# A change to a kernel

A Trainium2 kernel in raw Bass. Each change is traced through the code before it is run; then its result is given, and at the end why.

## The inputs

From the reference program:

~~~python
kernel_name = 'mk_audio_tower_d1_tok_audfeat768_r4_da238d'
~~~

The reference program's inputs, by name, type and shape:

~~~text
x: float32 [64, 256, 192]
L0_tok_W_w: float32 [192, 192]
L0_tok_W_b: float32 [192]
L0_tok_b: float32 [192]
L0_tok_V_w: float32 [1, 192]
L0_tok_V_b: float32 [1]
L0_tok_P_w: float32 [192, 192]
L0_tok_P_b: float32 [192]
L0_attn_basis_w: float32 [64, 192]
L0_attn_core: float32 [64, 64]
L0_attn_head_residual: float32 [12, 64, 64]
L0_attn_value_w: float32 [192, 192]
L0_attn_value_b: float32 [192]
L0_ffn_gate_weight: float32 [8, 192]
L0_ffn_gate_bias: float32 [8]
L0_ffn_w1: float32 [8, 128, 192]
L0_ffn_w2: float32 [8, 192, 128]
L0_ffn_w3: float32 [8, 128, 192]
L0_ffn_sw1: float32 [128, 192]
L0_ffn_sw2: float32 [192, 128]
L0_ffn_sw3: float32 [128, 192]
~~~

## The kernel

This version passes the check below. Parts that the changes do not touch are left out, as marked.

~~~python
import numpy as np
import concourse.bass as bass
from concourse import mybir
from contextlib import ExitStack
F32 = mybir.dt.float32
F16 = mybir.dt.float16
I32 = mybir.dt.int32
ALU = mybir.AluOpType
ACT = mybir.ActivationFunctionType
AX = mybir.AxisListType
B, S, D = 64, 256, 192
PL, STRIDE = 4, 2
P = (S - PL) // STRIDE + 1
NH, R = 12, 64
HD = D // NH
HV = HD + 1
U = 4
NU = NH // U
UW = U * P
NP = NH // 2
QW = NP * P
E, TOPK, G = 8, 2, 4
I = 128
NE = E + 1
CUT = D + 1 - 128
SHIFT = 2.0 ** 15
TB = 4
NG = B // TB
LAST = B + 14
KT = D // 2
LAG = 4
RING = 3
HEADS_MADE, ATTN_SPLIT, HEADS_SPLIT = 0, 2, 3
W1_MAX, W3_MAX, W2_MAX, FFN_MAX, FFN_SCALES = 1, 2, 3, 4, 5
HI_SPLITS = {6: ("w2",), 7: (("w1", 0),), 8: (("w1", 1), ("w1", 2)), 9: (("w3", 0),),
             10: (("w3", 1),), 11: (("w3", 2),)}
LO_SPLITS = {7: "w2", 8: ("w1", 0), 9: ("w1", 1), 10: ("w3", 0), 11: ("w3", 1)}
def on(n):
    return 0 <= n < B
def upto(n):
    return min(n, B - 1) + 1
def is_number(it, which):
    return isinstance(it, int) and it == which
def walk(step):
    for it in range(LAST):
        step(it)
def windows(x):
    return bass.AP(tensor=x.tensor, offset=0, ap=[[S * D, B], [STRIDE * D, P + 1], [1, PL * D]])
def audio_tower(nc, x, x_t, w_tok, b_tok, v_tok, vb_tok, p_tok, attn_w, attn_vb, core, head_res,
                gate_w, gate_b, w1, w3, w2, eye, out):
    with ExitStack() as ctx:
        def sb(name, shape, dt=F32):
            return ctx.enter_context(nc.sbuf_tensor(name, shape, dt))
        def bank(name, n=1):
            return ctx.enter_context(nc.psum_tensor(name, [128, n * 512], F32))
        def sem(name):
            return ctx.enter_context(nc.semaphore(name))
# ... lines 58 to 62 left out
        gate_bias = sb("gate_bias", [128, E])
        eye_s = sb("eye_s", [128, 128])
        eye16 = sb("eye16", [128, 128], F16)
        AW = 128 + D
# ... lines 67 to 83 left out
        NSC = 7
# ... lines 85 to 97 left out
        dot = sb("dot", [128, 2, D])
        score = sb("score", [128, 2, PL])
        win_top = sb("win_top", [P, 2, 1])
        win_e = sb("win_e", [P, 2, PL])
# ... lines 102 to 120 left out
        lat_d = sb("lat_d", [128, 2, 2 * P], F16)
        q_pair = sb("q_pair", [128, 2, QW], F16)
        q_lows = sb("q_lows", [128, 2, QW], F16)
        vals = sb("vals", [P, 2, NH, HV])
        q_a = sb("q_a", [128, RING, NH * P], F16)
        attn_raw = q_a[:].rearrange("p a n -> p (a n)").bitcast(F32)[:, 0:3 * AW].rearrange("p (a n) -> p a n", a=3)
        q_b = sb("q_b", [128, RING, NH * P], F16)
        row_max = sb("row_max", [P, 2, NH])
        max_hl = sb("max_hl", [P, 2, 128], F16)
        max_hlT = sb("max_hlT", [2 * NH, 2, P], F16)
        probs = stage[0:P, 0:4 * UW].rearrange("p (a n) -> p a n", a=4)
        ctxT = stage[:, 4 * UW:4 * UW + 2 * NU * P].rearrange("p (a n) -> p a n", a=2)
        recip = sb("recip", [P, NH])
        logits = sb("logits", [P, B, E])
        late = z2T_flat[:].bitcast(F32)
        FW = 3 * NE * I
        end = B * 3 * P // 2
        w1_raw, w3_raw = (late[:, end - m * FW:end - (m - 1) * FW].rearrange("p (a n) -> p a n", a=3) for m in (1, 2))
        w2_raw = late[:, end - 2 * FW - NE * D:end - 2 * FW].rearrange("p (e d) -> p e d", e=NE)
        ffn = {"w1": (W1, w1_raw, w1_hi, w1_lo), "w3": (W3, w3_raw, w3_hi, w3_lo)}
        choice = logits
        GW = TB * P
        over_a, over_b = (q[:].rearrange("p a n -> p (a n)") for q in (q_a, q_b))
        silu = over_a[:, 0:4 * GW].bitcast(F32).rearrange("p (a n) -> p a n", a=2)
        inner = over_b[:, 0:4 * GW].bitcast(F32).rearrange("p (a n) -> p a n", a=2)
        inner_hi = over_a[:, 4 * GW:6 * GW].rearrange("p (a n) -> p a n", a=2)
        inner_lo = over_b[:, 4 * GW:6 * GW].rearrange("p (a n) -> p a n", a=2)
        zd = q_pair[:].rearrange("p a n -> p (a n)").rearrange("p (r n) -> p r n", r=3)
        HALF = GW // 2
        sizes = (("sig", E), ("biased", E), ("masked", E), ("rank", E), ("cmp", E),
                 ("group", G), ("group_rank", G), ("group_cmp", G), ("norm", 1))
        room, at = {}, 0
        for name, width in sizes:
            room[name] = stage[0:P, at:at + B * width].rearrange("p (b e) -> p b e", e=width)
            at += B * width
        sig, biased, masked, rank, comp = (room[n] for n in ("sig", "biased", "masked", "rank", "cmp"))
        group, group_rank, group_cmp, norm = (room[n] for n in ("group", "group_rank", "group_cmp", "norm"))
        tok_bank, pool_bank, lat_bank, turn_bank = (bank(n) for n in ("tok_b", "pool_b", "lat_b_", "turn_b"))
        q_bank, max_bank, s_bank, ctx_bank = (bank(n) for n in ("q_bank", "max_b", "s_bank", "ctx_b"))
        banks = [tok_bank, pool_bank, lat_bank, s_bank, q_bank, max_bank, ctx_bank, turn_bank]
        att_ps = turn_bank[0:P, 0:NU * 128].rearrange("p (h d) -> p h d", d=32)
        lat16 = lat_bank[:, :].bitcast(F16)
        turn16 = turn_bank[:, :].bitcast(F16)
        s = {n: sem(n) for n in (
            "tok_params", "attn_params", "head_params", "w1_params", "w3_params", "w2_params",
            "amax_part", "amax_done", "prep", "consts", "tok_ready", "attn_ready", "heads_ready", "ffn_scaled",
            "ffn_hi", "ffn_lo", "zd_in0", "zd_in1", "zd_in2",
            "xT_in0", "xT_in1", "wins_in0", "wins_in1", "shifted0", "shifted1",
            "max_rows0", "max_rows1", "max_rows2", "spread0", "spread1", "spread2",
            "tok_psum", "pooledT_psum", "h_psum", "z1T_psum", "lat_psum",
            "val_psum", "q_psum", "max_psum", "s_psum", "ctx_psum", "maxT_psum", "att_psum",
            "z2T_psum", "logit_psum",
            "tanh_done", "win_exp", "pooledT_copied", "h_copied", "xn1", "z1T_copied", "lat_hi", "q_hi",
            "exp_done", "maxT_copied", "ctxT_copied", "xn2", "z2_hi", "z2T_copied",
            "score_done", "win_max_done", "win_z_done", "win_r_done", "stats1", "mv1", "lat_lo", "val_done",
            "q_lo", "max_done", "max_hi", "max_hl_done", "recip_done", "att_done", "res_done", "stats2", "mv2",
            "logits_copied",
            "prod_done", "half_done", "pooled_done", "vpe_done", "rstd_done", "shift1", "shift2",
            "z1_hi", "z1_done", "z2_done", "lat_copied",
            "gate_tanh", "gate_step", "ranks_started", "h1_psum", "h3_psum", "silu_done", "inner_done",
            "inner_hi_done", "inner_lo_done", "y_psum", "acc_done", "last_acc", "stored",
        )}
        block = ctx.enter_context(nc.Block())
        @block.sync
        def _(sp):
            for dst, src in ((w_tok_s[:], w_tok), (b_tok_s[96:128, :], b_tok), (v_tok_s[:], v_tok),
                             (vb_s[:], vb_tok), (p_tok_s[:], p_tok), (eye_s[:], eye)):
                sp.dma_start(dst, src).then_inc(s["tok_params"], 16)
            for dst, src in ((attn_raw, attn_w), (value_b[:], attn_vb), (gate_raw[:], gate_w),
                             (gate_bias[:], gate_b)):
                sp.dma_start(dst, src).then_inc(s["attn_params"], 16)
            sp.dma_start(head_raw, head_res).then_inc(s["head_params"], 16)
            sp.dma_start(core_raw, core).then_inc(s["head_params"], 16)
            def load_tokens(n):
                if on(n):
                    if n >= 2:
                        sp.wait_ge(s["tok_psum"], n - 1)
                    sp.dma_start(xT[0:KT, n % 2, :, :],
                                 x_t[n, :, :].rearrange("(t p) q -> p t q", t=2)
                                 ).then_inc(s[f"xT_in{n % 2}"], 16)
            def load_frames(n):
                if on(n):
                    if n >= 2:
                        sp.wait_ge(s["half_done"], n - 1)
                    sp.dma_start(wins[:, n % 2, :, :].rearrange("p l d -> p (l d)"),
                                 windows(x)[n, :, :]).then_inc(s[f"wins_in{n % 2}"], 16)
            def shift_scores(n):
                if on(n):
                    sp.wait_ge(s["score_done"], n + 1)
                    sp.dma_start(score[0:P, n % 2, 2:4], score[1:128, n % 2, 0:2]).then_inc(s[f"shifted{n % 2}"], 16)
            def spread_hi(n):
                if on(n):
                    sp.wait_ge(s["q_hi"], NU * (n + 1))
                    for r in (0, R):
                        for c in (0, 1):
                            sp.dma_start(q_a[r:r + R, n % RING, c * QW:(c + 1) * QW],
                                         q_pair[c * R:(c + 1) * R, n % 2, :]).then_inc(s[f"spread{n % RING}"], 16)
            def spread_lo(n):
                if on(n):
                    sp.wait_ge(s["q_lo"], NU * (n + 1))
                    for c in (0, 1):
                        sp.dma_start(q_b[0:R, n % RING, c * QW:(c + 1) * QW],
                                     q_lows[c * R:(c + 1) * R, n % 2, :]).then_inc(s[f"spread{n % RING}"], 16)
            def spread_max(n):
                if on(n):
                    sp.wait_ge(s["maxT_copied"], n + 1)
                    sp.dma_start(q_b[R:R + 2, n % RING, :].rearrange("r (h n) -> r h n", h=NH),
                                 max_hlT[:, n % 2, :]).then_inc(s[f"max_rows{n % RING}"], 16)
            def step(it):
                spread_lo(it - 12)
                spread_max(it - 12)
                load_frames(it - 6)
                load_tokens(it - 2)
                shift_scores(it - 5)
                spread_hi(it - 11)
                if is_number(it, W1_MAX - 1):
                    sp.dma_start(w1_raw, w1.rearrange("p (a n) -> p a n", a=3)).then_inc(s["w1_params"], 16)
                if is_number(it, W3_MAX - 1):
                    sp.dma_start(w3_raw, w3.rearrange("p (a n) -> p a n", a=3)).then_inc(s["w3_params"], 16)
                if is_number(it, W2_MAX - 1):
                    sp.dma_start(w2_raw, w2).then_inc(s["w2_params"], 16)
            walk(step)
            def copy_last_block(k):
                if k < 2 * NG:
                    g = k % NG
                    if k < NG:
                        sp.wait_ge(s["z2T_copied"], TB * (g + 1))
                    if k >= 3:
                        sp.wait_ge(s["h3_psum"], k - 2 if k < NG + 3 else NG + E * (k - NG - 2))
                    sp.dma_start(zd[R:128, k % 3, :].rearrange("p (b n) -> p b n", b=TB),
                                 z2T[0:R, TB * g:TB * g + TB, 1, :]).then_inc(s[f"zd_in{k % 3}"], 16)
            sp.wait_ge(s["q_hi"], NU * B)
            sp.wait_ge(s["max_done"], NU * B)
            for r in range(RING):
                sp.wait_ge(s[f"spread{r}"], 16 * 6 * ((B - 1 - r) // RING + 1))
            for k in range(NG + 3):
                copy_last_block(k)
            def store(first, count):
                for rows in (slice(0, 112), slice(112, P)):
                    sp.dma_start(out[first:first + count, rows, :].rearrange("b p d -> p b d"),
                                 res[rows, first:first + count, :]).then_inc(s["stored"], 16)
            for g in range(NG - 1):
                sp.wait_ge(s["acc_done"], E * (g + 1) + NG)
                store(TB * g, TB)
                copy_last_block(NG + 3 + g)
            for half_ in range(2):
                sp.wait_ge(s["last_acc"], half_ + 1)
                store(B - TB + 2 * half_, 2)
            sp.wait_ge(s["stored"], 2 * 16 * (NG + 1))
        @block.gpsimd
        def _(pool):
            for m, (place, value) in enumerate((
                    (xT[KT:KT + 1, :, 1, :], 1.0), (pooled[:, :, D:D + 1], 1.0), (vals[:, :, :, HD:HV], 1.0),
                    (q_b[R:128, :, :], 0.0), (lat_b[R:128, :, :], 0.0), (lat_b[R:R + 2, :, :], SHIFT),
                    (eps[:], 1e-5), (minus_half[:], -0.5), (lat_d[:], 0.0), (max_hl[:], 0.0), (mv[:], 1.0))):
# ... lines 276 to 301 left out
            def both(n):
                return 0 <= n < B + LAG
# ... lines 304 to 320 left out
            def first_shift(n):
                if on(n):
                    pool.wait_ge(s["rstd_done"], n + 1)
                    pool.tensor_scalar(shift[:, n % 2, 0:1], mv[:, n % 2, 0, 0:1], rstd[:, n % 2, 0:1], -1.0,
                                       ALU.mult, ALU.mult).then_inc(s["shift1"], 1)
            def second_shift(n):
                if LAG <= n < B + LAG:
                    pool.wait_ge(s["rstd_done"], n + 1)
                    pool.tensor_scalar(shift[:, n % 2, 1:2], mv[:, n % 2, 1, 0:1], rstd[:, n % 2, 1:2], -1.0,
                                       ALU.mult, ALU.mult).then_inc(s["shift2"], 1)
            def first_hi(n):
                if on(n):
                    pool.wait_ge(s["xn1"], n + 1)
                    if n >= 2:
                        pool.wait_ge(s["z1T_psum"], n - 1)
                    pool.tensor_copy(z1[:, n % 2, 0:D], xn1[:, n % 2, :]).then_inc(s["z1_hi"], 1)
            def first_lo(n):
                if on(n):
                    pool.wait_ge(s["z1_hi"], n + 1)
                    pool.tensor_tensor(z1[:, n % 2, D:2 * D], xn1[:, n % 2, :], z1[:, n % 2, 0:D],
                                       ALU.subtract).then_inc(s["z1_done"], 1)
            def latent_copy(n):
                if on(n):
                    pool.wait_ge(s["lat_hi"], n + 1)
                    pool.tensor_copy(lat_b[0:R, n % RING, :], lat_a[0:R, n % RING, :]).then_inc(s["lat_copied"], 1)
            def second_lo(n):
                if on(n):
                    pool.wait_ge(s["xn2"], n + 1)
                    pool.wait_ge(s["z2_hi"], n + 1)
                    pool.tensor_tensor(z2[:, n % 2, D:2 * D], xn2[:, n % 2, :], z2[:, n % 2, 0:D],
                                       ALU.subtract).then_inc(s["z2_done"], 1)
# ... lines 352 to 359 left out
            def step(it):
                second_lo(it - 13)
                variance(it - 8)
                power_of(it - 8)
                first_shift(it - 8)
                first_hi(it - 8)
                first_lo(it - 8)
                latent_copy(it - 9)
                weigh(it - 5)
                second_shift(it - 8)
                halve(it - 5)
                pool_up(it - 5)
                if is_number(it, FFN_MAX):
                    pool.wait_ge(s["amax_part"], 4)
                    pool.partition_all_reduce(amax_all[:, W1:NSC], amax[:, W1:NSC], 128,
                                              bass.bass_isa.ReduceOp.absmax).then_inc(s["amax_done"], 1)
                if it == B + 12:
                    inner_los(0, 0)
# ... lines 378 to 387 left out
        def _(act):
            def tanh(n):
                if on(n):
                    act.wait_ge(s["tok_psum"], n + 1)
                    act.activation(tok_bank[:, 0:2 * D], tok_bank[:, 0:2 * D], ACT.Tanh).then_inc(s["tanh_done"], 1)
            def window_exp(n):
                if on(n):
                    act.wait_ge(s["win_max_done"], n + 1)
                    if n >= 2:
                        act.wait_ge(s["prod_done"], n - 1)
                        act.wait_ge(s["win_z_done"], n - 1)
                    act.activation(win_e[:, n % 2, :], score[0:P, n % 2, :], ACT.Exp,
                                   bias=win_top[:, n % 2, :]).then_inc(s["win_exp"], 1)
            def copy_pooledT(n):
                if on(n):
                    act.wait_ge(s["pooledT_psum"], n + 1)
                    if n >= 2:
                        act.wait_ge(s["h_psum"], n - 1)
                    act.activation(pooledT[:, n % 2, :], pool_bank[:, 0:2 * P],
                                   ACT.Copy).then_inc(s["pooledT_copied"], 1)
            def copy_h(n):
                if on(n):
                    act.wait_ge(s["h_psum"], n + 1)
                    act.wait_ge(s["win_r_done"], n + 1)
                    act.activation(res[:, n, :], pool_bank[0:P, 0:D], ACT.Copy,
                                   scale=win_r[:, n % 2, :]).then_inc(s["h_copied"], 1)
            def first_norm(n):
                if on(n):
                    act.wait_ge(s["shift1"], n + 1)
                    if n >= 2:
                        act.wait_ge(s["z1_done"], n - 1)
                    act.activation(xn1[:, n % 2, :], res[:, n, :], ACT.Identity, bias=shift[:, n % 2, 0:1],
                                   scale=rstd[:, n % 2, 0:1]).then_inc(s["xn1"], 1)
            def copy_z1T(n):
                if on(n):
                    act.wait_ge(s["z1T_psum"], n + 1)
                    if n >= 2:
                        act.wait_ge(s["lat_psum"], n - 1)
                        act.wait_ge(s["val_psum"], n - 1)
                    act.activation(z1T[:, n % 2, :, :], lat16[:, 0:384].rearrange("p (c n) -> p c n", c=3)[:, :, 0:P],
                                   ACT.Copy).then_inc(s["z1T_copied"], 1)
            def latent_low_rows(n):
                if on(n):
                    act.wait_ge(s["lat_psum"], n + 1)
                    if n >= 2:
                        act.wait_ge(s["max_psum"], NU * (n - 1))
                    act.activation(lat_d[R:128, n % 2, P:2 * P], lat_bank[R:128, 0:P], ACT.Copy)
            def latent_high_rows(n):
                if on(n):
                    act.activation(lat_d[0:R, n % 2, 0:P], lat_bank[0:R, 0:P], ACT.Copy)
            def latent_again(n):
                if on(n):
                    if n >= RING:
                        act.wait_ge(s["s_psum"], NU * (n - RING + 1))
                    act.activation(lat_a[0:R, n % RING, :], lat_bank[0:R, 0:P], ACT.Copy).then_inc(s["lat_hi"], 1)
            def query_hi(u, n):
                if on(n):
                    act.wait_ge(s["q_psum"], NU * n + u + 1)
                    if n >= 2 and u == 0:
                        act.wait_ge(s[f"spread{(n - 2) % RING}"], 16 * 6 * ((n - 2) // RING + 1))
                    act.activation(q_pair[:, n % 2, u * 2 * P:(u + 1) * 2 * P], q_bank[:, 0:2 * P],
                                   ACT.Copy).then_inc(s["q_hi"], 1)
            def copy_maxT(n):
                if on(n):
                    act.wait_ge(s["maxT_psum"], n + 1)
                    if n >= 2:
                        act.wait_ge(s[f"max_rows{(n - 2) % RING}"], 16 * ((n - 2) // RING + 1))
                    act.activation(max_hlT[:, n % 2, :], lat16[0:2 * NH, 0:P], ACT.Copy).then_inc(s["maxT_copied"], 1)
            def exps(u, n):
                if on(n):
                    if u == 0 and n == 0:
                        act.wait_ge(s["heads_ready"], 1)
                    act.wait_ge(s["s_psum"], NU * n + u + 1)
                    if n >= 2 or n == 1 and u:
                        act.wait_ge(s["ctx_psum"], n if u else n - 1)
                    act.activation(probs[:, (NU * n + u) % 4, :], s_bank[0:P, 0:UW], ACT.Exp,
                                   scale=exp_scale[0:P, :]).then_inc(s["exp_done"], 1)
            def copy_ctxT(n):
                if on(n):
                    act.wait_ge(s["ctx_psum"], n + 1)
                    if n >= 2:
                        act.wait_ge(s["att_psum"], n - 1)
                    act.activation(ctxT[:, n % 2, :], ctx_bank[:, 0:NU * P], ACT.Copy).then_inc(s["ctxT_copied"], 1)
            def second_norm(n):
                if on(n):
                    act.wait_ge(s["shift2"], n + 1)
                    if n >= 2:
                        act.wait_ge(s["z2_done"], n - 1)
                    act.activation(xn2[:, n % 2, :], res[:, n, :], ACT.Identity, bias=shift[:, (n + LAG) % 2, 1:2],
                                   scale=rstd[:, (n + LAG) % 2, 1:2]).then_inc(s["xn2"], 1)
            def second_hi(n):
                if on(n):
                    act.wait_ge(s["shift2"], n + 1)
                    if n >= 2:
                        act.wait_ge(s["z2T_psum"], n - 1)
                    act.activation(z2[:, n % 2, 0:D], res[:, n, :], ACT.Identity, bias=shift[:, (n + LAG) % 2, 1:2],
                                   scale=rstd[:, (n + LAG) % 2, 1:2]).then_inc(s["z2_hi"], 1)
            def copy_z2T(n):
                if on(n):
                    act.wait_ge(s["z2T_psum"], n + 1)
                    act.activation(z2T[:, n, :, :], turn16[:, 0:384].rearrange("p (c n) -> p c n", c=3)[:, :, 0:P],
                                   ACT.Copy).then_inc(s["z2T_copied"], 1)
            def silus(n, half_):
                act.wait_ge(s["h1_psum"], n + 1)
                if n >= 2:
                    act.wait_ge(s["inner_done"], 2 * (n - 1))
                act.activation(silu[:, half_, :], banks[half_][:, 0:TB * P], ACT.Silu,
                               scale=power[:, W1:W1 + 1]).then_inc(s["silu_done"], 1)
            def inner_his(n, half_):
                for m in range(2):
                    act.wait_ge(s["inner_done"], 2 * n + m + 1)
                    if n >= 2 and m == 0:
                        act.wait_ge(s["y_psum"], n - 1)
                    part = slice(m * HALF, (m + 1) * HALF)
                    act.activation(inner_hi[:, half_, part], inner[:, half_, part],
                                   ACT.Copy).then_inc(s["inner_hi_done"], 1)
            def step(it):
                copy_ctxT(it - 11)
                query_hi(2, it - 9)
                copy_z1T(it - 8)
                exps(0, it - 10)
                second_hi(it - 12)
                latent_low_rows(it - 8)
                latent_high_rows(it - 8)
                latent_again(it - 8)
                second_norm(it - 12)
                exps(1, it - 10)
                copy_h(it - 6)
                query_hi(0, it - 8)
                copy_maxT(it - 9)
                exps(2, it - 10)
                first_norm(it - 7)
                window_exp(it - 3)
                query_hi(1, it - 8)
                tanh(it - 1)
                copy_pooledT(it - 5)
                copy_z2T(it - 13)
                for part in HI_SPLITS.get(it, ()) if isinstance(it, int) else ():
                    if part == "w2":
                        act.wait_ge(s["ffn_scaled"], 1)
                        act.activation(w2_hi[:], w2_raw, ACT.Copy,
                                       scale=inverse[:, W2:W2 + 1]).then_inc(s["ffn_hi"], 1)
                    else:
                        c, raw, hi, lo = ffn[part[0]]
                        act.activation(hi[:, part[1], :], raw[:, part[1], :], ACT.Copy,
                                       scale=inverse[:, c:c + 1]).then_inc(s["ffn_hi"], 1)
                if it == B + 11:
                    silus(0, 0)
                if it == B + 12:
                    inner_his(0, 0)
                    silus(1, 1)
                if it == B + 13:
                    inner_his(1, 1)
            walk(step)
            act.wait_ge(s["logits_copied"], B)
            act.activation(logits[:], logits[:], ACT.Tanh, scale=gate_scale[0:P, :]).then_inc(s["gate_tanh"], 1)
            for n in range(2, NE * NG):
                silus(n, n % 2)
                inner_his(n, n % 2)
        @block.vector
        def _(dve):
            prepared = [0]
            def link(ins):
                prepared[0] += 1
                ins.then_inc(s["prep"], 1)
                dve.wait_ge(s["prep"], prepared[0])
            def scale_of(c0, c1):
                link(dve.tensor_scalar(amax_all[:, c0:c1], amax_all[:, c0:c1], 2.0 ** -100, None, ALU.max))
                link(dve.tensor_scalar(power[:, c0:c1].bitcast(I32), amax_all[:, c0:c1].bitcast(I32),
                                       0x7F800000, None, ALU.bitwise_and))
                link(dve.reciprocal(inverse[:, c0:c1], power[:, c0:c1]))
            def split(hi, lo, raw, lo_raw, hi_part, c):
                link(dve.tensor_scalar(hi, raw, inverse[:, c:c + 1], None, ALU.mult))
                link(dve.scalar_tensor_tensor(lo, lo_raw, inverse[:, c:c + 1], hi_part, ALU.mult, ALU.subtract))
            link(dve.memset(ctx_bank[:, :], 0.0))
            dve.wait_ge(s["tok_params"], 16 * 6)
            link(dve.tensor_copy(eye16[:], eye_s[:]))
            dve.tensor_tensor(w_tok_s[96:128, 1, :], w_tok_s[96:128, 1, :], b_tok_s[96:128, :],
                              ALU.add).then_inc(s["tok_ready"], 1)
            def biggest(c, src, axis):
                return dve.tensor_reduce(amax[:, c:c + 1], src, axis, ALU.max, apply_absolute_value=True)
# ... lines 569 to 592 left out
            def split_heads():
                pair_raw = head_raw.rearrange("p (q a) s -> p q (a s)", a=2)
                split(head_hi[:], head_lo[:], pair_raw, pair_raw, head_hi[:], HEADS)
                link(dve.tensor_tensor(exp_scale[:], power[:, BASIS:BASIS + 1], power[:, BASIS:BASIS + 1], ALU.mult))
                link(dve.tensor_tensor(exp_scale[:], exp_scale[:], power[:, HEADS:HEADS + 1], ALU.mult))
                dve.tensor_scalar(exp_scale[:], exp_scale[:], R ** -0.5, None, ALU.mult).then_inc(s["heads_ready"], 1)
            def measure(c, params, raw):
                dve.wait_ge(params, 16)
                biggest(c, raw, AX.XY).then_inc(s["amax_part"], 1)
            def scale_ffn():
                dve.wait_ge(s["amax_done"], 2)
                scale_of(W1, NSC)
                link(dve.tensor_scalar(inner_scale[:], inverse[:, W1:W1 + 1], 0.25, None, ALU.mult))
                link(dve.tensor_tensor(down_scale[:], power[:, W1:W1 + 1], power[:, W3:W3 + 1], ALU.mult))
                link(dve.tensor_tensor(down_scale[:], down_scale[:], power[:, W2:W2 + 1], ALU.mult))
                dve.tensor_scalar(down_scale[:], down_scale[:], 4.0, None, ALU.mult).then_inc(s["ffn_scaled"], 1)
            def split_lo(part):
                last = ("w3", 2) if part == ("w3", 1) else part
                done = [p for i in sorted(HI_SPLITS) for p in HI_SPLITS[i]].index(last) + 1
                dve.wait_ge(s["ffn_hi"], done)
                if part == "w2":
                    dve.scalar_tensor_tensor(w2_lo[:], w2_raw, inverse[:, W2:W2 + 1], w2_hi[:],
                                             ALU.mult, ALU.subtract).then_inc(s["ffn_lo"], 1)
                else:
                    (c, raw, hi, lo), tile = ffn[part[0]], part[1]
                    rows, src = (slice(0, 128), 0) if tile == 0 else (slice(0, R), 1) if c == W1 else (slice(R, 128), 2)
                    dve.scalar_tensor_tensor(lo[rows, tile, :], raw[rows, src, :], inverse[rows, c:c + 1],
                                             hi[rows, src, :], ALU.mult, ALU.subtract).then_inc(s["ffn_lo"], 1)
            def score_token(c, n):
                if on(n):
                    if c == 0:
                        dve.wait_ge(s["tanh_done"], n + 1)
                        if n >= 2:
                            dve.wait_ge(s["win_exp"], n - 1)
                    ins = dve.tensor_tensor_reduce(
                        out=dot[:, c, :], in0=tok_bank[:, c * D:(c + 1) * D], in1=v_tok_s[:], scale=1.0,
                        scalar=vb_s[:, 0:1], op0=ALU.mult, op1=ALU.add, accum_out=score[:, n % 2, c:c + 1])
                    if c == 1:
                        ins.then_inc(s["score_done"], 1)
            def window_max(n):
                if on(n):
                    dve.wait_ge(s[f"shifted{n % 2}"], 16 * (n // 2 + 1))
                    dve.tensor_reduce(win_top[:, n % 2, :], score[0:P, n % 2, :], AX.X, ALU.max,
                                      negate=True).then_inc(s["win_max_done"], 1)
            def window_sum(n):
                if on(n):
                    dve.wait_ge(s["win_exp"], n + 1)
                    if n >= 2:
                        dve.wait_ge(s["pooledT_psum"], n - 1)
                    dve.tensor_reduce(pooled[:, n % 2, D:D + 1], win_e[:, n % 2, :], AX.X,
                                      ALU.add).then_inc(s["win_z_done"], 1)
            def window_recip(n):
                if on(n):
                    dve.wait_ge(s["win_z_done"], n + 1)
                    if n >= 2:
                        dve.wait_ge(s["h_copied"], n - 1)
                    dve.reciprocal(win_r[:, n % 2, :], pooled[:, n % 2, D:D + 1]).then_inc(s["win_r_done"], 1)
            def first_stats(n):
                if on(n):
                    dve.wait_ge(s["h_copied"], n + 1)
                    if n >= 1:
                        dve.wait_ge(s["mv1"], n)
                    dve.bn_stats(stats[:, 0, :], res[:, n, :]).then_inc(s["stats1"], 1)
            def first_mean(n):
                if on(n):
                    dve.wait_ge(s["stats1"], n + 1)
                    if n >= 2:
                        dve.wait_ge(s["shift1"], n - 1)
                    dve.bn_aggr(mv[:, n % 2, 0, :], stats[:, 0, :]).then_inc(s["mv1"], 1)
            def latent_lo(n):
                if on(n):
                    dve.wait_ge(s["lat_hi"], n + 1)
                    dve.tensor_tensor(lat_a[R:128, n % RING, :], lat_bank[R:128, 0:P], lat_d[R:128, n % 2, P:2 * P],
                                      ALU.subtract).then_inc(s["lat_lo"], 1)
            def value_copy(n):
                if on(n):
                    dve.wait_ge(s["val_psum"], n + 1)
                    if n >= 2:
                        dve.wait_ge(s["ctx_psum"], n - 1)
                    dve.scalar_tensor_tensor(
                        vals[:, n % 2, :, 0:HD], max_bank[0:P, 0:D].rearrange("p (h d) -> p h d", d=HD),
                        power[0:P, VALUE:VALUE + 1], value_b[0:P, :].rearrange("p (h d) -> p h d", d=HD),
                        ALU.mult, ALU.add).then_inc(s["val_done"], 1)
            def query_lo(u, n):
                if on(n):
                    dve.wait_ge(s["q_hi"], NU * n + u + 1)
                    cols = slice(u * 2 * P, (u + 1) * 2 * P)
                    dve.tensor_tensor(q_lows[:, n % 2, cols], q_bank[:, 0:2 * P], q_pair[:, n % 2, cols],
                                      ALU.subtract).then_inc(s["q_lo"], 1)
            def maxima(u, n):
                if on(n):
                    dve.wait_ge(s["max_psum"], NU * n + u + 1)
                    dve.tensor_reduce(row_max[:, n % 2, :].rearrange("p (a q) -> p q a", a=2)[:, 2 * u:2 * u + 2, :],
                                      max_bank[0:P, 0:UW].rearrange("p (q a m) -> p q a m", q=2, a=2),
                                      AX.X, ALU.max).then_inc(s["max_done"], 1)
# ... lines 688 to 700 left out
            def attention_recip(n):
                if on(n):
                    dve.wait_ge(s["att_psum"], n + 1)
                    dve.reciprocal(recip[:], att_ps[:, :, HD]).then_inc(s["recip_done"], 1)
# ... lines 705 to 710 left out
            def residual(n):
                if on(n):
                    dve.wait_ge(s["att_done"], n + 1)
                    row = res[:, n, :].rearrange("p (h d) -> p h d", d=HD)
                    dve.tensor_tensor(row, att_ps[:, :, 0:HD], row, ALU.add).then_inc(s["res_done"], 1)
# ... lines 716 to 727 left out
            def gate_logits(n):
                if on(n):
                    dve.wait_ge(s["logit_psum"], n + 1)
                    dve.tensor_reduce(logits[:, n, :], turn_bank[0:P, 0:2 * E].rearrange("p (c e) -> p e c", c=2),
                                      AX.X, ALU.add).then_inc(s["logits_copied"], 1)
# ... lines 733 to 752 left out
            def step(it):
                attention_scale(it - 11)
                max_hi(it - 9)
                residual(it - 11)
                latent_lo(it - 8)
                second_stats(it - 11)
                max_lo(it - 9)
                second_mean(it - 11)
                value_copy(it - 9)
                first_stats(it - 6)
                window_recip(it - 4)
                query_lo(0, it - 8)
                window_max(it - 3)
                gate_logits(it - 14)
                first_mean(it - 6)
                maxima(0, it - 8)
                window_sum(it - 3)
                query_lo(1, it - 8)
                score_token(0, it - 1)
                maxima(1, it - 8)
                score_token(1, it - 1)
                query_lo(2, it - 8)
                attention_recip(it - 10)
                maxima(2, it - 8)
                if is_number(it, HEADS_MADE):
                    make_heads()
                if is_number(it, ATTN_SPLIT):
                    split_attn()
                if is_number(it, HEADS_SPLIT):
                    split_heads()
                if is_number(it, W1_MAX):
                    measure(W1, s["w1_params"], w1_raw[:, 0:2, :])
                if is_number(it, W3_MAX):
                    measure(W3, s["w3_params"], w3_raw[:, 0:2, :])
                if is_number(it, W2_MAX):
                    measure(W2, s["w2_params"], w2_raw)
                if is_number(it, FFN_SCALES):
                    scale_ffn()
                if isinstance(it, int) and it in LO_SPLITS:
                    split_lo(LO_SPLITS[it])
                if it == B + 11:
                    inners(0, 0)
                if it == B + 13:
                    inners(1, 1)
            walk(step)
            steps = [0]
            def then(ins):
                steps[0] += 1
                ins.then_inc(s["gate_step"], 1)
                dve.wait_ge(s["gate_step"], steps[0])
            def compare(out_, val, tmp, n, d):
                then(dve.tensor_tensor(tmp[:, :, 0:n - d], val[:, :, 0:n - d], val[:, :, d:n], ALU.is_ge))
                then(dve.tensor_tensor(out_[:, :, d:n], out_[:, :, d:n], tmp[:, :, 0:n - d], ALU.add))
                then(dve.tensor_tensor(out_[:, :, 0:n - d], out_[:, :, 0:n - d], tmp[:, :, 0:n - d], ALU.subtract))
            def of_group(values):
                return (values.rearrange("p b g -> p (b g)").unsqueeze(2).to_broadcast([P, B * G, E // G]))
# ... lines 809 to 843 left out
            gate_part(0)
            for n in range(1, NG):
                inners(n + 1, (n + 1) % 2)
                accumulate(n, n, E, n % 2)
                gate_part(n)
            def experts(g, last=False):
                for e in range(E):
                    n = NG + E * g + e
                    if not (last and e == E - 1):
                        inners(n + 1, 1 - e % 2)
                    accumulate(n, g, e, e % 2)
            for g in range(NG):
                experts(g, last=(g == NG - 1))
        @block.tensor
        def _(pe):
            def mm(out_, lhsT, rhs, start=True, stop=True):
                return pe.matmul(out_, lhsT, rhs, start=start, stop=stop)
            def split_product(out_, left, right):
                terms = [(0, 0), (1, 0), (2, 0), (0, 1), (1, 1)]
                for m, (tile, lo) in enumerate(terms):
                    last = mm(out_, left(tile, lo), right(tile, lo), start=(m == 0), stop=(m == len(terms) - 1))
                return last
            def norm_transposes(dst16, z, par):
                for c in range(3):
                    last = pe.transpose(dst16[:, c * 128:c * 128 + P], z[:, par, c * 128:(c + 1) * 128],
                                        eye16[0:P, 0:P])
                return last
            def token_layer(c, n):
                if on(n):
                    if c == 0:
                        if n == 0:
                            pe.wait_ge(s["consts"], 11)
                            pe.wait_ge(s["tok_ready"], 1)
                        pe.wait_ge(s[f"xT_in{n % 2}"], 16 * (n // 2 + 1))
                        if n >= 1:
                            pe.wait_ge(s["score_done"], n)
                    for tile, k in enumerate((KT, KT + 1)):
                        last = mm(tok_bank[:, c * D:(c + 1) * D], xT[0:k, n % 2, tile, c * 128:(c + 1) * 128],
                                  w_tok_s[0:k, tile, :], start=(tile == 0), stop=(tile == 1))
                    if c == 1:
                        last.then_inc(s["tok_psum"], 1)
            def bank_free(*readers):
                for done, n in readers:
                    if on(n):
                        pe.wait_ge(done, n + 1)
                        return
            def pooled_transposes(n, *readers):
                if on(n):
                    bank_free(*readers)
                    pe.wait_ge(s["pooled_done"], n + 1)
                    pe.wait_ge(s["win_z_done"], n + 1)
                    for tile, at in enumerate((0, CUT)):
                        last = pe.transpose(pool_bank[:, tile * P:(tile + 1) * P], pooled[:, n % 2, at:at + 128],
                                            eye_s[0:P, 0:P])
                    last.then_inc(s["pooledT_psum"], 1)
            def pooled_layer(n, *readers):
                if on(n):
                    bank_free(*readers)
                    pe.wait_ge(s["pooledT_copied"], n + 1)
                    for tile in range(2):
                        last = mm(pool_bank[0:P, 0:D], pooledT[:, n % 2, tile * P:(tile + 1) * P], p_tok_s[:, tile, :],
                                  start=(tile == 0), stop=(tile == 1))
                    last.then_inc(s["h_psum"], 1)
            def first_transposes(n, *readers):
                if on(n):
                    bank_free(*readers)
                    pe.wait_ge(s["z1_done"], n + 1)
                    norm_transposes(lat16, z1, n % 2).then_inc(s["z1T_psum"], 1)
            def latent_layer(n, *readers):
                if on(n):
                    if n == 0:
                        pe.wait_ge(s["attn_ready"], 1)
                    bank_free(*readers)
                    pe.wait_ge(s["z1T_copied"], n + 1)
                    split_product(lat_bank[:, 0:P], lambda tile, lo: (attn_lo if lo else attn_hi)[:, tile, 0:128],
                                  lambda tile, lo: z1T[:, n % 2, tile, :]).then_inc(s["lat_psum"], 1)
            def max_transpose(n, *readers):
                if on(n):
                    bank_free(*readers)
                    pe.wait_ge(s["max_hl_done"], n + 1)
                    pe.transpose(lat16[:, 0:P], max_hl[:, n % 2, :], eye16[0:P, 0:P]).then_inc(s["maxT_psum"], 1)
            def queries(u, n):
                if on(n):
                    if u == 0 and n == 0:
                        pe.wait_ge(s["heads_ready"], 1)
                    if u == 0:
                        pe.wait_ge(s["lat_lo"], n + 1)
                    if n >= 1 or u:
                        pe.wait_ge(s["q_lo"], NU * n + u)
                    for k in range(2):
                        o = q_bank[:, k * P:(k + 1) * P]
                        mm(o, head_hi[:, 2 * u + k, :], lat_a[:, n % RING, :], stop=False)
                        last = mm(o, head_lo[:, 2 * u + k, :], lat_a[:, n % RING, :], start=False)
                    last.then_inc(s["q_psum"], 1)
            def max_scores(u, n, vals_before=-1):
                if on(n):
                    pe.wait_ge(s["q_hi"], NU * n + u + 1)
                    bank_free((s["val_done"], vals_before))
                    if n >= 1 or u:
                        pe.wait_ge(s["max_done"], NU * n + u)
                    for k in range(2):
                        c = (2 * u + k) * P
                        last = mm(max_bank[0:P, k * 2 * P:(k + 1) * 2 * P], q_pair[:, n % 2, c:c + P],
                                  lat_d[:, n % 2, :])
                    last.then_inc(s["max_psum"], 1)
# ... lines 949 to 958 left out
            def scores(u, n):
                if on(n):
# ... lines 961 to 967 left out
                    cols = slice(u * UW, (u + 1) * UW)
                    mm(s_bank[0:P, 0:UW], lat_a[:, n % RING, :], q_a[:, n % RING, cols], stop=False)
                    mm(s_bank[0:P, 0:UW], lat_b[:, n % RING, :], q_b[:, n % RING, cols],
                       start=False).then_inc(s["s_psum"], 1)
            def weighted(n):
                if on(n):
                    pe.wait_ge(s["exp_done"], NU * (n + 1))
                    pe.wait_ge(s["val_done"], n + 1)
                    if n >= 1:
                        pe.wait_ge(s["ctxT_copied"], n)
                    for u in range(NU):
                        for h in range(U):
                            last = pe.matmul(ctx_bank[32 * h:32 * h + HV, u * P:(u + 1) * P], vals[:, n % 2, u * U + h, :],
                                             probs[:, (NU * n + u) % 4, h * P:(h + 1) * P],
                                             start=True, stop=True, tile_position=(0, 32 * h))
                    last.then_inc(s["ctx_psum"], 1)
            def attention_transposes(n, *readers):
                if on(n):
                    bank_free(*readers)
                    pe.wait_ge(s["ctxT_copied"], n + 1)
                    for u in range(NU):
                        last = pe.transpose(turn_bank[0:P, u * 128:(u + 1) * 128], ctxT[:, n % 2, u * P:(u + 1) * P],
                                            eye_s[:])
                    last.then_inc(s["att_psum"], 1)
            def second_transposes(n, *readers):
                if on(n):
                    bank_free(*readers)
                    pe.wait_ge(s["z2_done"], n + 1)
                    norm_transposes(turn16, z2, n % 2).then_inc(s["z2T_psum"], 1)
            def gate_layer(n, *readers):
                if on(n):
                    bank_free(*readers)
                    pe.wait_ge(s["z2T_copied"], n + 1)
                    for tile in range(3):
                        last = mm(turn_bank[0:P, 0:2 * E], z2T[:, n, tile, :],
                                  gate_hl[:, tile, :, :].rearrange("p c e -> p (c e)"),
                                  start=(tile == 0), stop=(tile == 2))
                    last.then_inc(s["logit_psum"], 1)
            def wait_all(*readers):
                for name, count in readers:
                    pe.wait_ge(s[name], count)
            def tile_of(n):
                return (n, E) if n < NG else ((n - NG) // E, (n - NG) % E)
            def full_row(n, first, opens):
# ... lines 1012 to 1017 left out
                if opens and n >= 2:
                    pe.wait_ge(s[read], each * (n - 1))
                mm(h, hi[:, 0, cols], z[:, :, 0, :], start=opens, stop=False)
                mm(h, hi[:, 1, cols], z[:, :, 1, :], start=False, stop=False)
                mm(h, hi[:, 2, cols], z[:, :, 2, :], start=False, stop=False)
                last = mm(h, lo[:, 0, cols], z[:, :, 0, :], start=False, stop=not opens)
                if not opens:
                    last.then_inc(s[done], 1)
            def full_rows(n, opens):
                full_row(n, 0, opens)
                full_row(n, 2, opens)
            def half_rows(n, opens):
                g, e = tile_of(n)
                z = z2T[:, TB * g:TB * g + TB, :, :]
                cols = slice(e * I, (e + 1) * I)
                h1, h3 = (banks[first + n % 2][:, 0:TB * P] for first in (0, 2))
                k = n if n < NG else NG + g
                if opens and n >= 2:
                    pe.wait_ge(s["silu_done"], n - 1)
                    pe.wait_ge(s["inner_done"], 2 * (n - 1))
                pe.wait_ge(s[f"zd_in{k % 3}"], 16 * (k // 3 + 1))
                a = mm(h1, w1_lo[0:R, 1, cols], z[0:R, :, 1, :], start=opens, stop=not opens)
                b = mm(h3, w3_lo[R:128, 1, cols], zd[R:128, k % 3, :], start=opens, stop=not opens)
                if not opens:
                    a.then_inc(s["h1_psum"], 1)
                    b.then_inc(s["h3_psum"], 1)
            def down(n, e, half_):
                if n >= 2:
                    pe.wait_ge(s["acc_done"], n - 1)
                for b in range(TB):
                    if b % 2 == 0:
                        pe.wait_ge(s["inner_lo_done"], 2 * n + 1 + b // 2)
                    y = banks[4 + 2 * half_ + b // 2][0:P, (b % 2) * 256:(b % 2) * 256 + D]
                    cols = slice(b * P, (b + 1) * P)
                    mm(y, inner_hi[:, half_, cols], w2_hi[:, e, :], stop=False)
                    mm(y, inner_hi[:, half_, cols], w2_lo[:, e, :], start=False, stop=False)
                    last = mm(y, inner_lo[:, half_, cols], w2_hi[:, e, :], start=False)
                last.then_inc(s["y_psum"], 1)
            def step(it):
                max_transpose(it - 9, (s["lat_lo"], it - 8), (s["z1T_copied"], it - 8), (s["maxT_copied"], it - 10))
                scores(2, it - 10)
                gate_layer(it - 14, (s["res_done"], it - 11), (s["z2T_copied"], it - 14), (s["logits_copied"], it - 15))
                token_layer(1, it - 1)
                max_scores(0, it - 8, vals_before=it - 9)
                queries(1, it - 8)
                second_transposes(it - 13, (s["logits_copied"], it - 14), (s["res_done"], it - 11), (s["z2T_copied"], it - 14))
                pooled_transposes(it - 5, (s["h_copied"], it - 6), (s["pooledT_copied"], it - 6))
                weighted(it - 10)
                max_scores(1, it - 8)
                queries(2, it - 8)
                first_transposes(it - 7, (s["maxT_copied"], it - 9), (s["lat_lo"], it - 8), (s["z1T_copied"], it - 8))
                scores(0, it - 9)
                attention_transposes(it - 10, (s["z2T_copied"], it - 13), (s["logits_copied"], it - 14), (s["res_done"], it - 11))
                max_scores(2, it - 8)
                latent_layer(it - 7, (s["z1T_copied"], it - 7), (s["maxT_copied"], it - 9), (s["lat_lo"], it - 8))
                token_layer(0, it)
                scores(1, it - 9)
                pooled_layer(it - 5, (s["pooledT_copied"], it - 5), (s["h_copied"], it - 6))
                value_layer(it - 8, 2, it - 8)
                queries(0, it - 7)
                if it == B + 8:
                    wait_all(("score_done", B), ("maxT_copied", B), ("lat_lo", B), ("z2T_copied", TB),
                             ("ffn_hi", 7), ("ffn_lo", 5))
                    full_row(0, 0, True)
                if it == B + 9:
                    full_row(0, 2, True)
                if it == B + 10:
                    wait_all(("h_copied", B), ("exp_done", NU * B), ("z2T_copied", 3 * TB))
                    half_rows(0, False)
                    half_rows(1, True)
                if it == B + 11:
                    full_row(1, 0, False)
                if it == B + 12:
                    full_row(1, 2, False)
                if it == B + 13:
                    wait_all(("q_lo", NU * B), ("max_done", NU * B), ("val_done", B), ("ctxT_copied", B))
                    down(0, E, 0)
            walk(step)
            wait_all(("logits_copied", B), ("res_done", B), ("z2T_copied", B))
            for n in range(2, NE * NG, 2):
                full_rows(n, True)
                half_rows(n, False)
                half_rows(n + 1, True)
                down(n - 1, tile_of(n - 1)[1], 1)
                full_rows(n + 1, False)
                down(n, tile_of(n)[1], 0)
            down(NE * NG - 1, E - 1, 1)
def kernel(**inputs):
    import concourse.bacc as bacc
    from concourse.bass_utils import run_bass_kernel_spmd
    v = {n: np.asarray(a) for n, a in inputs.items()}
    f32 = np.float32
    def two_tiles(w, bias):
        t = np.zeros((128, 2, D), f32)
        t[:, 0] = w.T[0:128]
        t[128 - CUT:127, 1] = w.T[128:D]
        t[127, 1] = bias
        return t
    def three_tiles(w):
        t = w.T
        return np.stack([t[0:128], np.concatenate([t[128:D], t[0:R]]), t[R:D]], 1)
    def halves(w, bias):
        t = np.zeros((128, 2, D), f32)
        t[0:KT] = w.T.reshape(2, KT, D).transpose(1, 0, 2)
        t[KT, 1] = bias
        return t
# ... lines 1124 to 1130 left out
    laid = {
# ... lines 1132 to 1140 left out
        "core": np.tile(v["L0_attn_core"], (2, 1)),
        "head_res": np.tile(heads, (2, 1, 1)),
# ... lines 1143 to 1151 left out
    for name, a in laid.items():
        a = np.ascontiguousarray(a)
        arrays[f"in_{name}"] = a
        args.append(nc.dram_tensor(f"in_{name}", a.shape, mybir.dt.from_np(a.dtype), kind="ExternalInput").ap())
    args.append(nc.dram_tensor("out", (B, P, D), F32, kind="ExternalOutput").ap())
# ... lines 1157 to 1160 left out
~~~

## The check

Each version is built for the chip and then run in the instruction-level simulator with its race detector on. The run must end, and the outputs must be finite and agree with the reference within bounds. A version can fail by a data race, a semaphore race, a deadlock, NaN or inf, wrong values, a read of memory that it has not written, or a refusal by the build. The simulator fills memory that was never written with NaN and refuses most reads of bytes that still belong to an earlier tile.

## Change 1, to the kernel above

~~~diff
--- before.py
+++ after.py
@@ -159,13 +159,14 @@
         q_bank, max_bank, s_bank, ctx_bank = (bank(n) for n in ("q_bank", "max_b", "s_bank", "ctx_b"))
         banks = [tok_bank, pool_bank, lat_bank, s_bank, q_bank, max_bank, ctx_bank, turn_bank]
         att_ps = turn_bank[0:P, 0:NU * 128].rearrange("p (h d) -> p h d", d=32)
+        next_scores = tok_bank[0:P, 2 * D:2 * D + 4].rearrange("p (a c) -> p a c", a=2)
         lat16 = lat_bank[:, :].bitcast(F16)
         turn16 = turn_bank[:, :].bitcast(F16)
         s = {n: sem(n) for n in (
             "tok_params", "attn_params", "head_params", "w1_params", "w3_params", "w2_params",
             "amax_part", "amax_done", "prep", "consts", "tok_ready", "attn_ready", "heads_ready", "ffn_scaled",
             "ffn_hi", "ffn_lo", "zd_in0", "zd_in1", "zd_in2",
-            "xT_in0", "xT_in1", "wins_in0", "wins_in1", "shifted0", "shifted1",
+            "xT_in0", "xT_in1", "wins_in0", "wins_in1", "shift_psum", "shifted",
             "max_rows0", "max_rows1", "max_rows2", "spread0", "spread1", "spread2",
             "tok_psum", "pooledT_psum", "h_psum", "z1T_psum", "lat_psum",
             "val_psum", "q_psum", "max_psum", "s_psum", "ctx_psum", "maxT_psum", "att_psum",
@@ -204,10 +205,6 @@
                         sp.wait_ge(s["half_done"], n - 1)
                     sp.dma_start(wins[:, n % 2, :, :].rearrange("p l d -> p (l d)"),
                                  windows(x)[n, :, :]).then_inc(s[f"wins_in{n % 2}"], 16)
-            def shift_scores(n):
-                if on(n):
-                    sp.wait_ge(s["score_done"], n + 1)
-                    sp.dma_start(score[0:P, n % 2, 2:4], score[1:128, n % 2, 0:2]).then_inc(s[f"shifted{n % 2}"], 16)
             def spread_hi(n):
                 if on(n):
                     sp.wait_ge(s["q_hi"], NU * (n + 1))
@@ -231,7 +228,6 @@
                 spread_max(it - 12)
                 load_frames(it - 6)
                 load_tokens(it - 2)
-                shift_scores(it - 5)
                 spread_hi(it - 11)
                 if is_number(it, W1_MAX - 1):
                     sp.dma_start(w1_raw, w1.rearrange("p (a n) -> p a n", a=3)).then_inc(s["w1_params"], 16)
@@ -631,7 +627,9 @@
                         ins.then_inc(s["score_done"], 1)
             def window_max(n):
                 if on(n):
-                    dve.wait_ge(s[f"shifted{n % 2}"], 16 * (n // 2 + 1))
+                    dve.wait_ge(s["shift_psum"], n + 1)
+                    dve.tensor_copy(score[0:P, n % 2, 2:4], next_scores[:, n % 2, :]).then_inc(s["shifted"], 1)
+                    dve.wait_ge(s["shifted"], n + 1)
                     dve.tensor_reduce(win_top[:, n % 2, :], score[0:P, n % 2, :], AX.X, ALU.max,
                                       negate=True).then_inc(s["win_max_done"], 1)
             def window_sum(n):
@@ -882,6 +880,12 @@
                                   w_tok_s[0:k, tile, :], start=(tile == 0), stop=(tile == 1))
                     if c == 1:
                         last.then_inc(s["tok_psum"], 1)
+            def shift_scores(n):
+                if on(n):
+                    pe.wait_ge(s["score_done"], n + 1)
+                    if n >= 2:
+                        pe.wait_ge(s["shifted"], n - 1)
+                    mm(next_scores[:, n % 2, :], eye_s[:, 1:128], score[:, n % 2, 0:2]).then_inc(s["shift_psum"], 1)
             def bank_free(*readers):
                 for done, n in readers:
                     if on(n):
@@ -1063,6 +1067,7 @@
                 second_transposes(it - 13, (s["logits_copied"], it - 14), (s["res_done"], it - 11), (s["z2T_copied"], it - 14))
                 pooled_transposes(it - 5, (s["h_copied"], it - 6), (s["pooledT_copied"], it - 6))
                 weighted(it - 10)
+                shift_scores(it - 2)
                 max_scores(1, it - 8)
                 queries(2, it - 8)
                 first_transposes(it - 7, (s["maxT_copied"], it - 9), (s["lat_lo"], it - 8), (s["z1T_copied"], it - 8))
~~~

### Trace

1. The hunks in order.
 - `next_scores`: a view of `tok_bank[0:P, 384:388]` as [127, 2, 2], since 2*D = 384 and P = 127.
 - Semaphores: `shifted0`/`shifted1` become `shift_psum` and `shifted`.
 - SP: `shift_scores` and its call at `it - 5` go.
 - DVE `window_max`: waits `shift_psum`, copies from `tok_bank` to `score[0:P, n % 2, 2:4]`, increments and waits `shifted`, then reduces.
 - PE `shift_scores`: waits `score_done` (and `shifted` from n = 2), then a matmul into `tok_bank`.
 - PE `step`: `shift_scores(it - 2)` after `weighted(it - 10)`.

2. Bounds and operands. `tok_bank` is [128, 512] fp32; columns 384..387 fit in its one 2 KiB bank. The stationary operand is `eye_s[:, 1:128]` (K = 128, M = 127), the moving operand is `score[:, n % 2, 0:2]` (K = 128, N = 2), and the output is [127, 2]. All are fp32. The DVE copy has one PSUM input and an SBUF output. These are legal by shape and memory.

3. Values. Output row m is the sum over k of eye[k, m+1] * score[k], which is score[m+1]. The removed DMA moved `score[1:128, ..., 0:2]` to rows 0..126, so the mapping is the same. All 128 rows of columns 0:2 are written by the two `score_token` calls before `score_done` reaches n+1, so no unwritten row enters the sum.

4. Does the default `start=True` damage a token sum? The Trainium skill's PSUM page says a first matmul clears the written bits of the whole bank in its quadrants, but not the data. `token_layer` runs its tile 0 and tile 1 matmuls back to back per `c`, and `shift_scores` never falls between the two. Finished sums keep their data, so the values stand.

5. Byte reuse of `next_scores`. Slot n % 2 is rewritten at n = 2 only after `shifted` >= 1, which is copy 0; n = 63 waits for 62, which is copy 61. The copy of n waits `shift_psum` >= n+1. That closes the slot's bytes in both directions.

6. Byte reuse of `score`. `score_token(0, n)` waits `win_exp` >= n-1, so window n-2 has been exponentiated. That chain passes through `win_max_done`, and so through `shift_psum` for n-2, so the matmul's read is finished. The copy into 2:4 for n comes later on DVE than that same wait, so ACT's read of the slot is over. The reduce waits `shifted` >= n+1 after the copy, with one increment of 1 per n; no other printed line increments either new semaphore.

7. Removed waits. SP loses `score_done` >= n+1. `load_tokens` carries its own `tok_psum` wait, `load_frames` its `half_done` wait, and the spreads their own; none relied on the removed one.

8. Can it hang? At `it = 2` PE needs `score_done` >= 1 for `shift_scores(0)`, and `token_layer(0, 1)` at `it = 1` already needed that. `window_max(0)` on DVE at `it = 3` needs PE's `it = 2`. In a middle trip, `it = 30`, `shift_scores(28)` needs `shifted` >= 27, from `window_max(26)` on DVE at trip 29, which needs PE's trip 28. At the tail, `shift_scores(63)` is at `it = 65` and `window_max(63)` at `it = 66`. The dependencies point backward, so no cycle appears in the printed lines.

9. Who else uses this bank? `token_layer` writes 0:384 on PE, `tanh` reads and writes 0:384 on ACT, and `score_token` reads on DVE. Before the change these three took turns: `tok_psum`, then `tanh_done`, then `score_done`. The Trainium skill states that two engines on one bank and quadrant at once collide even at disjoint columns, so column 384 gives no protection.

10. Is `shift_scores(n)` ordered with `tanh(n+1)`? At `it = 2` PE issues `token_layer(1, 1)`, whose last matmul raises `tok_psum` to 2, then directly `shift_scores(0)`, the calls between being off. ACT's `tanh(1)` waits exactly `tok_psum` >= 2. PE's wait is `score_done` >= 1, already met for `token_layer(0, 1)`. Neither waits for the other: PE may write columns 384:386 while ACT reads and writes 0:384, in all four quadrants.

11. Could other waits order them in a middle trip? At `it = 30`, the printed PE waits before `shift_scores(28)` include `h_copied` through `copy_h(24)` and `exp_done` through `exps(2, 20)`. Both stand before `tanh(29)` in ACT's step. The later `q_hi` wait in `max_scores(1, 22)` comes after the shift and concerns `query_hi(1, 22)`, still before `tanh(29)`. The body of `scores` is partly left out, but at `it = 2` it is off, so it cannot help there.

12. Is the DVE copy ordered with the next token matmuls? `window_max(2)` is on DVE at `it = 5`, after `score_token(1, 3)` at `it = 4` raised `score_done` to 4. PE's `token_layer(0, 4)` at `it = 4` waits `score_done` >= 4. The copy's own wait, `shift_psum` >= 3, was met earlier in that PE trip. So PE can write `tok_bank[:, 0:192]` while DVE reads 384:386 of the same bank. `token_layer` never waits on `shifted` for the copy of this n. A second unordered pair.

13. At the end, `full_row(0, 0, True)` at `it = 72` reuses the first bank, after waiting `maxT_copied` >= 64 and `lat_lo` >= 64. `lat_lo` for 63 comes from DVE's trip 71, long after the copy at 66. That reuse is ordered.

14. Weighing: values, bytes, counts and progress all close. What remains is bank sharing, with at least these pairs: the matmul against `tanh` from `it = 2`, then the copy against `token_layer`. No semaphore separates either pair, and the first arises on the first use of the new matmul. The forecast is a race reported as a PSUM bank conflict on `tok_bank`; a pass would need a check that looks only at bytes.

Verdict before the run: it fails with a data race (chance of passing: 14 in 100).

### Result

The version failed with a data race.

~~~text
PsumBankConflict: PSUM bank conflict (core 0): Activation READ(tok_b) and the earlier PE WRITE(tok_b) both use PSUM bank 0, partitions 0-31, and nothing orders them: the earlier instruction is PE instruction #9 and engine Activation is only synchronized with PE instructions through #8.
Prior Instruction I-13703 :  PE Matmult wait:S[score_done]>=1 out=[dt.float32@tok_b_set+384:[[512, 127], [1, 2]]] in=[dt.float32@score_set:[[8, 128], [1, 2]], dt.float32@eye_s_set+1:[[128, 128], [1, 127]]] start_tensor_calc=True stop_tensor_calc=True tile_size=(128, 128) tile_position=(0, 0)  update:S[shift_psum]++1
Current Instruction I-3861 : ACT Activation wait:S[tok_psum]>=2 out=[dt.float32@tok_b_set:[[512, 128], [1, 384]]] in=[dt.float32@tok_b_set:[[512, 128], [1, 384]], 0, 1, 0] func=ActivationFunctionType.Tanh  update:S[tanh_done]++1
~~~

## Trying a fix

Steps 9 and 10 found it: PE Matmult #9 (`score_done` >= 1) and Activation (`tok_psum` >= 2) share bank 0, and ACT has seen PE only through #8. The matmul needs PE's turn on `tok_bank`; the DVE copy needs DVE's turn, between `tanh_done` and `score_done`.

~~~diff
--- before.py
+++ after.py
@@ -626,8 +626,10 @@
                     if c == 1:
                         ins.then_inc(s["score_done"], 1)
-            def window_max(n):
+            def copy_shifted(n):
                 if on(n):
                     dve.wait_ge(s["shift_psum"], n + 1)
                     dve.tensor_copy(score[0:P, n % 2, 2:4], next_scores[:, n % 2, :]).then_inc(s["shifted"], 1)
+            def window_max(n):
+                if on(n):
                     dve.wait_ge(s["shifted"], n + 1)
                     dve.tensor_reduce(win_top[:, n % 2, :], score[0:P, n % 2, :], AX.X, ALU.max,
@@ -769,4 +771,5 @@
                 score_token(0, it - 1)
                 maxima(1, it - 8)
+                copy_shifted(it - 2)
                 score_token(1, it - 1)
                 query_lo(2, it - 8)
@@ -1068,5 +1071,4 @@
                 pooled_transposes(it - 5, (s["h_copied"], it - 6), (s["pooledT_copied"], it - 6))
                 weighted(it - 10)
-                shift_scores(it - 2)
                 max_scores(1, it - 8)
                 queries(2, it - 8)
@@ -1076,4 +1078,5 @@
                 max_scores(2, it - 8)
                 latent_layer(it - 7, (s["z1T_copied"], it - 7), (s["maxT_copied"], it - 9), (s["lat_lo"], it - 8))
+                shift_scores(it - 1)
                 token_layer(0, it)
                 scores(1, it - 9)
~~~

`shift_scores(n)` now precedes `token_layer(0, n + 1)` under the same `score_done` count, so `tok_psum` covers it before `tanh(n + 1)`. The copy of n follows `tanh_done` >= n + 2 and precedes the `score_done` increment that PE awaits. Slot counts and tail stay closed: shift 63 at trip 64, copy at 65. The new risk is a cycle over the earlier waits or an unseen user of the bank in left-out lines; both look small. Chance of passing: 90 in 100.

The patched version passed the check.

The run confirms that the moved matmul and copy build, finish with right values and raise no race; it was not run on a chip. The patch cures both pairs by placing each access in its engine's turn. The forecast's sentence on the copy of n fails in both halves for n = 63: `score_token(0, 64)` is off and `tanh_done` ends at 64, and `score_token(1, 64)` is off, so no `score_done` increment follows the copy. No tanh or token matmul follows there, and step 13's `lat_lo` wait still orders the copy before the bank is reused. Neither move was tested alone.

## Why change 1 failed

The Trainium skill's PSUM page gives the rule: two engines on one bank and quadrant at once collide, even at disjoint columns. Before the change `tok_psum`, `tanh_done` and `score_done` passed the whole bank from PE to ACT to DVE and back, and no access stood outside those turns until `full_row(0, 0, True)` at `it = 72` reuses the bank.

A chip would be harmed if two such accesses overlapped in time: the page gives a `PSUM_COLLISION` error, with colliding reads mostly wrong. That overlap is not run.

The trace in hindsight. Steps 9 and 10 decided it: bank sharing at disjoint columns, then the very pair in the message. Recounted: 2 * 192 = 384, and P = (256 - 4) // 2 + 1 = 127.

Step 11 left the body of `scores` open for middle trips, but at trip 2 it is off, so the finding did not rest on it.

Step 12's second pair, the DVE copy of 2 against `token_layer(0, 4)`, follows from the printed waits but was not run to a report. The patched version keeps the copy from `tok_bank` and issues it before `score_token(1, 3)`, whose increment `token_layer(0, 4)` awaits, so that pair is ordered too.

To carry over. When a new matmul output is placed in spare columns of a PSUM bank already in use, check it, and the read that fetches it, against every other engine's access to that bank and quadrant, not only against accesses to its own columns.
